# Order of the unit-2 Q/K and V projections within phase 0 on the tensor and vector engines

A Trainium2 kernel in raw Bass, reviewed for correctness before it was run.

## The reference

~~~python
import numpy as np
import jax
import jax.numpy as jnp
def _softmax(x, axis=-1):
    return jax.nn.softmax(x, axis=axis)
def _gelu(x):
    return jax.nn.gelu(x, approximate=True)
def _silu(x):
    return jax.nn.silu(x)
def _sigmoid(x):
    return jax.nn.sigmoid(x)
def _layernorm(x, axis=-1, eps=1e-05):
    m = jnp.mean(x, axis=axis, keepdims=True)
    v = jnp.var(x, axis=axis, keepdims=True)
    return (x - m) / jnp.sqrt(v + eps)
def _scatter_add(tgt, idx, src, axis=0):
    return tgt.at[idx].add(src)
def _segment_sum(src, seg, n):
    return jax.ops.segment_sum(src, seg, n)
kernel_name = 'mk_xattn_seq_d2_seqx_r8_737aa5'
def setup_inputs(seed: int=0):
    np.random.seed(seed)
    _w = jnp.asarray
    def _rec_inputs():
        import jax
        import jax.numpy as jnp
        _rk = jax.random.key(seed)
        x = 7.22e-05 + 1 * jax.random.normal(jax.random.fold_in(_rk, 1), (16, 128, 256), jnp.float32)
        _lenS = 128 - jax.random.randint(jax.random.fold_in(_rk, 7), (16,), 0, max(1, 128 // 4) + 1, jnp.int32)
        _lenS2 = 128 - jax.random.randint(jax.random.fold_in(_rk, 8), (16,), 0, max(1, 128 // 4) + 1, jnp.int32)
        _ctx_2048P = jax.random.normal(jax.random.fold_in(_rk, 11), (16, 16, 256), jnp.float32)
        _ctx_2048c = jax.random.dirichlet(jax.random.fold_in(_rk, 511), 0.3 * jnp.ones((16,), jnp.float32), (16, 128))
        _ctx_2048t = jnp.einsum('bsk,bkd->bsd', _ctx_2048c, _ctx_2048P)
        _ctx_2048t = _ctx_2048t * jax.lax.rsqrt(jnp.mean(jnp.square(_ctx_2048t)) + 1e-12) * 0.953939
        ctx_2048 = 4.13588e-05 + 0.999923 * (_ctx_2048t + 0.3 * jax.random.normal(jax.random.fold_in(_rk, 611), (16, 128, 256), jnp.float32))
        _validS = jnp.arange(128)[None, :] < _lenS[:, None]
        _validS2 = jnp.arange(128)[None, :] < _lenS2[:, None]
        _causal = jnp.tril(jnp.ones((128, 128), dtype=bool))
        mask_Bx1xSxS2_ff0 = jnp.where(jnp.ones((16, 1, 128, 128), dtype=bool), 0.0, -1000000000.0).astype(jnp.float32)
        return (x, ctx_2048, mask_Bx1xSxS2_ff0)
    x, ctx_2048, mask_Bx1xSxS2_ff0 = _rec_inputs()
    def _L0_xattn_setup():
        import jax, jax.numpy as jnp
        import numpy as np
        H = 256
        NH = 32
        KVH = 8
        HD = H // NH
        GROUPS = NH // KVH
        EPS = 1e-06
        B, L, S = (4, 128, 128)
        def _gqa_forward(hidden_state, encoder_hidden_state, encoder_attention_mask, Wq, bq, Wk, bk, Wv, bv, Wo, bo, gamma, beta):
            b, l, _ = hidden_state.shape
            s = encoder_hidden_state.shape[1]
            q = hidden_state @ Wq + bq
            k = encoder_hidden_state @ Wk + bk
            v = encoder_hidden_state @ Wv + bv
            q = q.reshape(b, l, KVH, GROUPS, HD).transpose(0, 2, 3, 1, 4)
            k = k.reshape(b, s, KVH, HD).transpose(0, 2, 1, 3)
            v = v.reshape(b, s, KVH, HD).transpose(0, 2, 1, 3)
            scale = 1.0 / jnp.sqrt(jnp.asarray(HD, q.dtype))
            scores = jnp.einsum('bkgld,bksd->bkgls', q, k) * scale
            scores = scores + encoder_attention_mask[:, :, None, :, :]
            attn = jax.nn.softmax(scores, axis=-1)
            out = jnp.einsum('bkgls,bksd->bkgld', attn, v)
            out = out.transpose(0, 3, 1, 2, 4).reshape(b, l, H)
            out = out @ Wo + bo
            x = out + hidden_state
            mu = jnp.mean(x, axis=-1, keepdims=True)
            var = jnp.var(x, axis=-1, keepdims=True)
            return (x - mu) * jax.lax.rsqrt(var + EPS) * gamma + beta
        key = jax.random.key(seed)
        ks = jax.random.split(key, 12)
        sd = 0.02
        return {'hidden_state': jax.random.normal(ks[0], (B, L, H), jnp.float32), 'encoder_hidden_state': jax.random.normal(ks[1], (B, S, H), jnp.float32), 'encoder_attention_mask': jnp.zeros((B, 1, L, S), jnp.float32), 'Wq': jax.random.normal(ks[2], (H, H), jnp.float32) * sd, 'bq': jnp.zeros((H,), jnp.float32), 'Wk': jax.random.normal(ks[3], (H, KVH * HD), jnp.float32) * sd, 'bk': jnp.zeros((KVH * HD,), jnp.float32), 'Wv': jax.random.normal(ks[4], (H, KVH * HD), jnp.float32) * sd, 'bv': jnp.zeros((KVH * HD,), jnp.float32), 'Wo': jax.random.normal(ks[5], (H, H), jnp.float32) * sd, 'bo': jnp.zeros((H,), jnp.float32), 'gamma': jnp.ones((H,), jnp.float32), 'beta': jnp.zeros((H,), jnp.float32)}
    _L0_xattn_all = _L0_xattn_setup()
    _L0_xattn_in = {k: v for k, v in _L0_xattn_all.items() if k in ('Wq', 'bq', 'Wk', 'bk', 'Wv', 'bv', 'Wo', 'bo', 'gamma', 'beta')}
    del _L0_xattn_all
    def _L1_xattn_setup():
        import jax, jax.numpy as jnp
        import numpy as np
        H = 256
        NH = 32
        KVH = 8
        HD = H // NH
        GROUPS = NH // KVH
        EPS = 1e-06
        B, L, S = (4, 128, 128)
        def _gqa_forward(hidden_state, encoder_hidden_state, encoder_attention_mask, Wq, bq, Wk, bk, Wv, bv, Wo, bo, gamma, beta):
            b, l, _ = hidden_state.shape
            s = encoder_hidden_state.shape[1]
            q = hidden_state @ Wq + bq
            k = encoder_hidden_state @ Wk + bk
            v = encoder_hidden_state @ Wv + bv
            q = q.reshape(b, l, KVH, GROUPS, HD).transpose(0, 2, 3, 1, 4)
            k = k.reshape(b, s, KVH, HD).transpose(0, 2, 1, 3)
            v = v.reshape(b, s, KVH, HD).transpose(0, 2, 1, 3)
            scale = 1.0 / jnp.sqrt(jnp.asarray(HD, q.dtype))
            scores = jnp.einsum('bkgld,bksd->bkgls', q, k) * scale
            scores = scores + encoder_attention_mask[:, :, None, :, :]
            attn = jax.nn.softmax(scores, axis=-1)
            out = jnp.einsum('bkgls,bksd->bkgld', attn, v)
            out = out.transpose(0, 3, 1, 2, 4).reshape(b, l, H)
            out = out @ Wo + bo
            x = out + hidden_state
            mu = jnp.mean(x, axis=-1, keepdims=True)
            var = jnp.var(x, axis=-1, keepdims=True)
            return (x - mu) * jax.lax.rsqrt(var + EPS) * gamma + beta
        key = jax.random.key(seed)
        ks = jax.random.split(key, 12)
        sd = 0.02
        return {'hidden_state': jax.random.normal(ks[0], (B, L, H), jnp.float32), 'encoder_hidden_state': jax.random.normal(ks[1], (B, S, H), jnp.float32), 'encoder_attention_mask': jnp.zeros((B, 1, L, S), jnp.float32), 'Wq': jax.random.normal(ks[2], (H, H), jnp.float32) * sd, 'bq': jnp.zeros((H,), jnp.float32), 'Wk': jax.random.normal(ks[3], (H, KVH * HD), jnp.float32) * sd, 'bk': jnp.zeros((KVH * HD,), jnp.float32), 'Wv': jax.random.normal(ks[4], (H, KVH * HD), jnp.float32) * sd, 'bv': jnp.zeros((KVH * HD,), jnp.float32), 'Wo': jax.random.normal(ks[5], (H, H), jnp.float32) * sd, 'bo': jnp.zeros((H,), jnp.float32), 'gamma': jnp.ones((H,), jnp.float32), 'beta': jnp.zeros((H,), jnp.float32)}
    _L1_xattn_all = _L1_xattn_setup()
    _L1_xattn_in = {k: v for k, v in _L1_xattn_all.items() if k in ('Wq', 'bq', 'Wk', 'bk', 'Wv', 'bv', 'Wo', 'bo', 'gamma', 'beta')}
    del _L1_xattn_all
    return {'x': x, 'ctx_2048': ctx_2048, 'mask_Bx1xSxS2_ff0': mask_Bx1xSxS2_ff0, 'L0_xattn_Wq': _L0_xattn_in['Wq'], 'L0_xattn_bq': _L0_xattn_in['bq'], 'L0_xattn_Wk': _L0_xattn_in['Wk'], 'L0_xattn_bk': _L0_xattn_in['bk'], 'L0_xattn_Wv': _L0_xattn_in['Wv'], 'L0_xattn_bv': _L0_xattn_in['bv'], 'L0_xattn_Wo': _L0_xattn_in['Wo'], 'L0_xattn_bo': _L0_xattn_in['bo'], 'L0_xattn_gamma': _L0_xattn_in['gamma'], 'L0_xattn_beta': _L0_xattn_in['beta'], 'L1_xattn_Wq': _L1_xattn_in['Wq'], 'L1_xattn_bq': _L1_xattn_in['bq'], 'L1_xattn_Wk': _L1_xattn_in['Wk'], 'L1_xattn_bk': _L1_xattn_in['bk'], 'L1_xattn_Wv': _L1_xattn_in['Wv'], 'L1_xattn_bv': _L1_xattn_in['bv'], 'L1_xattn_Wo': _L1_xattn_in['Wo'], 'L1_xattn_bo': _L1_xattn_in['bo'], 'L1_xattn_gamma': _L1_xattn_in['gamma'], 'L1_xattn_beta': _L1_xattn_in['beta']}
def reference(x, ctx_2048, mask_Bx1xSxS2_ff0, L0_xattn_Wq, L0_xattn_bq, L0_xattn_Wk, L0_xattn_bk, L0_xattn_Wv, L0_xattn_bv, L0_xattn_Wo, L0_xattn_bo, L0_xattn_gamma, L0_xattn_beta, L1_xattn_Wq, L1_xattn_bq, L1_xattn_Wk, L1_xattn_bk, L1_xattn_Wv, L1_xattn_bv, L1_xattn_Wo, L1_xattn_bo, L1_xattn_gamma, L1_xattn_beta):
    import jax
    import jax.numpy as jnp
    def _L0_xattn_ref(hidden_state, encoder_hidden_state, encoder_attention_mask, Wq, bq, Wk, bk, Wv, bv, Wo, bo, gamma, beta):
        import jax, jax.numpy as jnp
        import numpy as np
        H = 256
        NH = 32
        KVH = 8
        HD = H // NH
        GROUPS = NH // KVH
        EPS = 1e-06
        B, L, S = (4, 128, 128)
        def _gqa_forward(hidden_state, encoder_hidden_state, encoder_attention_mask, Wq, bq, Wk, bk, Wv, bv, Wo, bo, gamma, beta):
            b, l, _ = hidden_state.shape
            s = encoder_hidden_state.shape[1]
            q = hidden_state @ Wq + bq
            k = encoder_hidden_state @ Wk + bk
            v = encoder_hidden_state @ Wv + bv
            q = q.reshape(b, l, KVH, GROUPS, HD).transpose(0, 2, 3, 1, 4)
            k = k.reshape(b, s, KVH, HD).transpose(0, 2, 1, 3)
            v = v.reshape(b, s, KVH, HD).transpose(0, 2, 1, 3)
            scale = 1.0 / jnp.sqrt(jnp.asarray(HD, q.dtype))
            scores = jnp.einsum('bkgld,bksd->bkgls', q, k) * scale
            scores = scores + encoder_attention_mask[:, :, None, :, :]
            attn = jax.nn.softmax(scores, axis=-1)
            out = jnp.einsum('bkgls,bksd->bkgld', attn, v)
            out = out.transpose(0, 3, 1, 2, 4).reshape(b, l, H)
            out = out @ Wo + bo
            x = out + hidden_state
            mu = jnp.mean(x, axis=-1, keepdims=True)
            var = jnp.var(x, axis=-1, keepdims=True)
            return (x - mu) * jax.lax.rsqrt(var + EPS) * gamma + beta
        return _gqa_forward(hidden_state, encoder_hidden_state, encoder_attention_mask, Wq, bq, Wk, bk, Wv, bv, Wo, bo, gamma, beta)
    def _L1_xattn_ref(hidden_state, encoder_hidden_state, encoder_attention_mask, Wq, bq, Wk, bk, Wv, bv, Wo, bo, gamma, beta):
        import jax, jax.numpy as jnp
        import numpy as np
        H = 256
        NH = 32
        KVH = 8
        HD = H // NH
        GROUPS = NH // KVH
        EPS = 1e-06
        B, L, S = (4, 128, 128)
        def _gqa_forward(hidden_state, encoder_hidden_state, encoder_attention_mask, Wq, bq, Wk, bk, Wv, bv, Wo, bo, gamma, beta):
            b, l, _ = hidden_state.shape
            s = encoder_hidden_state.shape[1]
            q = hidden_state @ Wq + bq
            k = encoder_hidden_state @ Wk + bk
            v = encoder_hidden_state @ Wv + bv
            q = q.reshape(b, l, KVH, GROUPS, HD).transpose(0, 2, 3, 1, 4)
            k = k.reshape(b, s, KVH, HD).transpose(0, 2, 1, 3)
            v = v.reshape(b, s, KVH, HD).transpose(0, 2, 1, 3)
            scale = 1.0 / jnp.sqrt(jnp.asarray(HD, q.dtype))
            scores = jnp.einsum('bkgld,bksd->bkgls', q, k) * scale
            scores = scores + encoder_attention_mask[:, :, None, :, :]
            attn = jax.nn.softmax(scores, axis=-1)
            out = jnp.einsum('bkgls,bksd->bkgld', attn, v)
            out = out.transpose(0, 3, 1, 2, 4).reshape(b, l, H)
            out = out @ Wo + bo
            x = out + hidden_state
            mu = jnp.mean(x, axis=-1, keepdims=True)
            var = jnp.var(x, axis=-1, keepdims=True)
            return (x - mu) * jax.lax.rsqrt(var + EPS) * gamma + beta
        return _gqa_forward(hidden_state, encoder_hidden_state, encoder_attention_mask, Wq, bq, Wk, bk, Wv, bv, Wo, bo, gamma, beta)
    x = _L0_xattn_ref(x, ctx_2048, mask_Bx1xSxS2_ff0, L0_xattn_Wq, L0_xattn_bq, L0_xattn_Wk, L0_xattn_bk, L0_xattn_Wv, L0_xattn_bv, L0_xattn_Wo, L0_xattn_bo, L0_xattn_gamma, L0_xattn_beta)
    x = _L1_xattn_ref(x, ctx_2048, mask_Bx1xSxS2_ff0, L1_xattn_Wq, L1_xattn_bq, L1_xattn_Wk, L1_xattn_bk, L1_xattn_Wv, L1_xattn_bv, L1_xattn_Wo, L1_xattn_bo, L1_xattn_gamma, L1_xattn_beta)
    return x
_drawn_inputs = setup_inputs
def setup_inputs(seed=0):
    import zlib
    import numpy as np
    out = dict(_drawn_inputs(seed))
    spreads = {'L0_xattn_bq': (0.0, 0.8),
     'L0_xattn_bk': (0.0, 0.8),
     'L0_xattn_bv': (0.0, 0.1),
     'L0_xattn_bo': (0.0, 0.1),
     'L0_xattn_gamma': (1.0, 0.2),
     'L0_xattn_beta': (0.0, 0.1),
     'L1_xattn_bq': (0.0, 0.8),
     'L1_xattn_bk': (0.0, 0.8),
     'L1_xattn_bv': (0.0, 0.1),
     'L1_xattn_bo': (0.0, 0.1),
     'L1_xattn_gamma': (1.0, 0.2),
     'L1_xattn_beta': (0.0, 0.1)}
    factors = {'L0_xattn_Wq': 8.0, 'L0_xattn_Wk': 8.0, 'L1_xattn_Wq': 8.0, 'L1_xattn_Wk': 8.0}
    for name, (base, spread) in spreads.items():
        noise = np.random.default_rng([zlib.crc32(name.encode()), seed]).standard_normal(out[name].shape)
        drawn = base * np.exp(spread * noise) if base else spread * noise
        out[name] = jnp.asarray(drawn.astype(out[name].dtype))
    for name, factor in factors.items():
        out[name] = (out[name] * factor).astype(out[name].dtype)
    return out
~~~

## The kernel before

This version failed with a data race:

~~~text
RaceCondition: Single-core race (core 0)
READ(ctx_sb) without proper synchronization with prior op WRITE(ctx_sb) that updates inputs_loaded to 64, but this READ only waited on inputs_loaded >= 32. The prior op is SDMA packets on HWDGE queue of SP (qSPDynamicHW) engines 0,1,2,3,4,5,6,7,8,9,10,11,12,13,14,15 (#17 on engine 0).
Prior Instruction I-76 :  SP DMACopy out=[dt.float32@ctx_sb_set+512:[[1024, 128], [128, 2], [1, 128]]] in=[dt.float32@ctxT_set+65536:[[128, 128], [16384, 2], [1, 128]]] queue=qSPDynamicHW mode=Copy oob_is_err=True cce_op=AluOpType.bypass single_packet=False ant_dge_precooked=True  update:S[inputs_loaded]+=16
Current Instruction I-9653 :  PE Matmult wait:S[v_ready]>=2 out=[dt.float32@misc_bank_set:[[512, 128], [1, 128]]] in=[dt.float32@wkv_sb_set+128:[[512, 128], [1, 128]], dt.float32@ctx_sb_set+512:[[1024, 128], [1, 128]]] start_tensor_calc=True stop_tensor_calc=False tile_size=(128, 128) tile_position=(0, 0) 
~~~

~~~python
from contextlib import ExitStack
import concourse.bass as bass
import numpy as np
from concourse import mybir
F32 = mybir.dt.float32
BF16 = mybir.dt.bfloat16
I32 = mybir.dt.int32
ALU = mybir.AluOpType
ACT = mybir.ActivationFunctionType
AX = mybir.AxisListType
P = 128
LAYERS, BATCH, L, S, D = 2, 16, 128, 128, 256
HEADS, KV, HD = 32, 8, 8
GROUP = HEADS // KV
KT = D // P
UNITS = LAYERS * BATCH
PARTS = 3
TERM_ROWS = PARTS * PARTS * HD
SCORE_ROWS = 96
MAX_ROW = 96
STACK_ROWS = MAX_ROW + PARTS
RING = 4
HALF = KV // 2
KVD = KV * HD
SCALE = float(HD) ** -0.5
EPS = 1e-6
TWO_ONES = float(np.array([0x3F803F80], np.uint32).view(np.float32)[0])
LOOPS = ((0, 4, 12), (1, 20, 28))
FIRST_PHASE, LAST_PHASE = -2, UNITS + 3
def live(u):
    return not isinstance(u, int) or 0 <= u < UNITS
def place(u, layer):
    return (u // BATCH, u % BATCH) if isinstance(u, int) else (layer, u - BATCH * layer)
def total(n, first, second, layer):
    if not isinstance(n, int):
        return n * first if layer == 0 else n * second + BATCH * (first - second)
    return first * min(n, BATCH) + second * max(n - BATCH, 0)
def need(engine, sem, count):
    if not isinstance(count, int) or count > 0:
        engine.wait_ge(sem, count)
def upto(u):
    return min(u, UNITS - 1) if isinstance(u, int) else u
def walk(engine, phase, first=FIRST_PHASE):
    for layer, start, end in LOOPS:
        for t in range(first, start + 1):
            phase(0, t, None)
        with engine.Fori(start, end - RING + 1, RING) as turn:
            for step in range(1, RING + 1):
                phase(turn, step, layer)
        first = end + 1
    for t in range(first, LAST_PHASE + 1):
        phase(0, t, None)
def cross_attention(nc, x, xT, ctxT, mask, w_q, w_kv, w_o, b_q, b_k, rows, out):
    with ExitStack() as ctx:
        def sb(name, shape, dt):
            return ctx.enter_context(nc.sbuf_tensor(name, shape, dt))
        def sem(name):
            return ctx.enter_context(nc.semaphore(name))
        q_scratch = nc.dram_tensor("q_scratch", (UNITS, PARTS, P, KT * L), BF16).ap()
        k_scratch = nc.dram_tensor("k_scratch", (BATCH, PARTS, LAYERS * KVD, S), BF16).ap()
        x_sb = sb("x_sb", [P, BATCH, D], F32)
        xT_sb = sb("xT_sb", [P, KT, BATCH, L], F32)
        ctx_sb = sb("ctx_sb", [P, RING, KT, S], F32)
        mask_sb = sb("mask_sb", [P, BATCH, S], F32)
        mask_parts = sb("mask_parts", [P, RING, PARTS, S], BF16)
        wq_sb = sb("wq_sb", [P, LAYERS, KT, D], F32)
        wkv_sb = sb("wkv_sb", [P, KT, 2, LAYERS * KVD], F32)
        wo_sb = sb("wo_sb", [P, LAYERS, KT, D], F32)
        bq_sb = sb("bq_sb", [P, LAYERS, KT], F32)
        bq_scaled = sb("bq_scaled", [P, LAYERS, KT], F32)
        bk_sb = sb("bk_sb", [LAYERS * KVD, 1], F32)
        rows_sb = sb("rows_sb", [P, LAYERS, 3 * D + KVD], F32)
        identf = sb("identf", [P, P], F32)
        ident = sb("ident", [P, P], BF16)
        qT = sb("qT", [P, KT * L], F32)
        kT = sb("kT", [P, S], F32)
        q_rest = sb("q_rest", [P, KT * L], F32)
        k_rest = sb("k_rest", [P, S], F32)
        mask_now = sb("mask_now", [P, S], F32)
        zeros = sb("zeros", [P, S], F32)
        held = sb("held", [P, RING], F32)
        held_v = sb("held_v", [P, 1], F32)
        m_rest = sb("m_rest", [P, S], F32)
        q_parts = sb("q_parts", [P, 2, PARTS, KT * L], BF16)
        k_parts = sb("k_parts", [P, 2, PARTS, S], BF16)
        q_stack = sb("q_stack", [P, RING, HEADS, L], BF16)
        k_stack = sb("k_stack", [P, RING, KV, S], BF16)
        row_max = sb("row_max", [P, 2, PARTS * HEADS], F32)
        max_rest = sb("max_rest", [PARTS * HEADS, L], F32)
        max_parts = sb("max_parts", [PARTS * HEADS, 2, L], BF16)
        v_ones = sb("v_ones", [P, RING, KV, 32], F32)
        v_next = sb("v_next", [P, BATCH, KVD], F32)
        probs = sb("probs", [P, 2, KV, GROUP * L], F32)
        oT_sb = sb("oT_sb", [P, 2, GROUP * L], F32)
        recip = sb("recip", [P, 2, 16], F32)
        attn = sb("attn", [P, D], F32)
        attnT = sb("attnT", [P, KT, L], F32)
        x_bo = sb("x_bo", [P, D], F32)
        z = sb("z", [P, D], F32)
        stats = sb("stats", [P, 6], F32)
        mean_var = sb("mean_var", [P, 2], F32)
        var_eps = sb("var_eps", [P, 1], F32)
        minus_half = sb("minus_half", [P, 1], F32)
        rstd = sb("rstd", [P, 1], F32)
        normed = sb("normed", [P, D], F32)
        scaled = sb("scaled", [P, D], F32)
        y = sb("y", [P, 2, D], F32)
        mask_top = sb("mask_top", [P, 1], F32)
        mask_any = sb("mask_any", [P, 1], F32)
        mask_flag = sb("mask_flag", [P, 1], I32)
        def bank(name):
            return ctx.enter_context(nc.psum_tensor(name, [P, 512], F32))
        s_bank = [bank("s_bank0"), bank("s_bank1")]
        t_bank = [bank("t_bank0"), bank("t_bank1")]
        oT_bank = bank("oT_bank")
        o_bank = bank("o_bank")
        qk_bank = bank("qk_bank")
        misc_bank = bank("misc_bank")
        weights_loaded = sem("weights_loaded")
        biases_loaded = sem("biases_loaded")
        rows_loaded = sem("rows_loaded")
        later_weights_loaded = sem("later_weights_loaded")
        x_loaded = sem("x_loaded")
        all_masks_loaded = sem("all_masks_loaded")
        inputs_loaded = sem("inputs_loaded")
        ident_step = sem("ident_step")
        pad_step = sem("pad_step")
        q_padded = sem("q_padded")
        k_padded = sem("k_padded")
        bias_scaled = sem("bias_scaled")
        flag_step = sem("flag_step")
        flag_ready = sem("flag_ready")
        mask_step = sem("mask_step")
        qk_projected = sem("qk_projected")
        v_projected = sem("v_projected")
        qk_read = sem("qk_read")
        v_ready = sem("v_ready")
        v_next_ready = sem("v_next_ready")
        q_split = sem("q_split")
        k_split = sem("k_split")
        q_stored = sem("q_stored")
        k_stored = sem("k_stored")
        stacks_loaded = sem("stacks_loaded")
        scores_ready = sem("scores_ready")
        max_done = sem("max_done")
        max_copied = sem("max_copied")
        maxT_ready = sem("maxT_ready")
        maxT_step = sem("maxT_step")
        max_rows_loaded = sem("max_rows_loaded")
        scoresT_ready = sem("scoresT_ready")
        exp_done = sem("exp_done")
        oT_ready = sem("oT_ready")
        oT_copied = sem("oT_copied")
        o_ready = sem("o_ready")
        recip_done = sem("recip_done")
        o_normed = sem("o_normed")
        attnT_ready = sem("attnT_ready")
        attnT_copied = sem("attnT_copied")
        proj_ready = sem("proj_ready")
        x_bo_ready = sem("x_bo_ready")
        rstd_ready = sem("rstd_ready")
        norm_step = sem("norm_step")
        affine_step = sem("affine_step")
        yT_ready = sem("yT_ready")
        yT_copied = sem("yT_copied")
        y_left = sem("y_left")
        MAXT_STEPS, NORM_STEPS, MASK_STEPS = 4, 5, 5
        QK_READS = (6, 4)
        STACK_DMAS = 4
        INPUT_DMAS = 2
        DVE_SPLITS = 1
        def split(engine, f, rest, parts, step, done):
            engine.tensor_tensor(rest, f, parts[0], ALU.subtract).then_inc(step, 1)
            engine.tensor_tensor(parts[1], f, parts[0], ALU.subtract).then_inc(step, 1)
            engine.wait_ge(step, done + 2)
            engine.tensor_tensor(parts[2], rest, parts[1], ALU.subtract).then_inc(step, 1)
        def split_qk(engine, u, ru, layer):
            need(engine, qk_read, total(u, *QK_READS, layer) + 4)
            split(engine, qT[:], q_rest[:], [q_parts[:, ru % 2, n] for n in range(PARTS)], q_split, 3 * u)
            if place(u, layer)[0] == 0:
                need(engine, qk_read, total(u + 1, *QK_READS, layer))
                split(engine, kT[:], k_rest[:], [k_parts[:, ru % 2, n] for n in range(PARTS)], k_split, 3 * u)
        block = ctx.enter_context(nc.Block())
        @block.sync
        def _(sp):
            xT_d = xT.rearrange("(k p) b l -> p k b l", p=P)
            def load_inputs(b, slot, loaded):
                for to, from_ in ((xT_sb[:, :, b], xT_d[:, :, b]),
                                  (ctx_sb[:, slot], ctxT[b].rearrange("(k p) s -> p k s", p=P))):
                    sp.dma_start(to, from_).then_inc(loaded, 16)
            sp.dma_start(wq_sb[:, 0], w_q[0].rearrange("(k p) n -> p k n", p=P)).then_inc(weights_loaded, 16)
            load_inputs(0, 0, weights_loaded)
            sp.dma_start(wkv_sb[:].rearrange("p k a n -> p k (a n)"),
                         w_kv.rearrange("(k p) n -> p k n", p=P)).then_inc(weights_loaded, 16)
            sp.dma_start(bq_sb[:], b_q).then_inc(biases_loaded, 16)
            sp.dma_start(bk_sb[:], b_k).then_inc(biases_loaded, 16)
            load_inputs(1, 1, inputs_loaded)
            sp.dma_start(rows_sb[:].rearrange("p a n -> p (a n)"), rows.partition_broadcast(P)).then_inc(rows_loaded, 16)
            sp.dma_start(mask_sb[:], mask.rearrange("b o l s -> l (b o) s")).then_inc(all_masks_loaded, 16)
            def phase(turn, step, loop_layer):
                t, r = turn + step, step % RING
                def of(per, k):
                    return turn * per + per * (step + k)
                if not isinstance(turn, int):
                    for count in (of(MAXT_STEPS, 0), of(16, -1), of(KV, -RING), of(3, 3), of(1, 0),
                                  of(16 * INPUT_DMAS, 2), of(16, 0), of(2, -3), of(16, -4), of(1, -3),
                                  of(16 * STACK_DMAS, 2), of(16, 3), of(KV, 3 - RING)):
                        sp.to_reg(count)
                def load_max_rows(k):
                    need(sp, maxT_step, of(MAXT_STEPS, k + 1))
                    need(sp, max_rows_loaded, of(16, k))
                    need(sp, scoresT_ready, of(KV, k + 1 - RING))
                    sp.dma_start(q_stack[MAX_ROW:MAX_ROW + PARTS, (r + k) % RING],
                                 max_parts[:, (r + k) % 2].rearrange("p (o l) -> p o l", o=1)).then_inc(max_rows_loaded, 16)
                if live(t - 1) and not (isinstance(t, int) and t - 1 == 0):
                    load_max_rows(-1)
                u, ru = t - 4, r
                if live(u):
                    layer, b = place(u, loop_layer)
                    need(sp, affine_step, of(2, -3))
                    need(sp, y_left, of(16, -4))
                    if layer == LAYERS - 1:
                        sp.dma_start(out[b], y[:, ru % 2]).then_inc(y_left, 16)
                    else:
                        need(sp, x_bo_ready, of(1, -3))
                        sp.dma_start(x_sb[:, b], y[:, ru % 2]).then_inc(y_left, 16)
                layer, b = place(t + 3, loop_layer)
                if (not isinstance(t, int) or 2 <= t + 3) and layer == 0:
                    need(sp, qk_projected, of(1, 0))
                    need(sp, v_projected, of(1, 0))
                    need(sp, inputs_loaded, of(16 * INPUT_DMAS, 2))
                    load_inputs(b, (r + 3) % RING, inputs_loaded)
                layer, b = place(t, loop_layer)
                if live(t) and layer == 0:
                    need(sp, x_loaded, of(16, 0))
                    sp.dma_start(x_sb[:, b], x[b]).then_inc(x_loaded, 16)
                u, ru = t + 2, (r + 2) % RING
                layer, b = place(u, loop_layer)
                if live(u):
                    need(sp, q_split, of(3, 3))
                    sp.dma_start(q_scratch[u].rearrange("a p n -> p a n"), q_parts[:, ru % 2]).then_inc(q_stored, 16)
                    if layer == 0:
                        need(sp, k_split, of(3, 3))
                        sp.dma_start(k_scratch[b].rearrange("a p n -> p a n"), k_parts[:, ru % 2]
                                     ).then_inc(k_stored, 16)
                u, ru = t + 2, (r + 2) % RING
                layer, b = place(u, loop_layer)
                if isinstance(t, int) and t == 0:
                    load_max_rows(0)
                if live(u):
                    need(sp, stacks_loaded, of(16 * STACK_DMAS, 2))
                    need(sp, scoresT_ready, of(KV, 3 - RING))
                    if isinstance(u, int) and u < RING:
                        need(sp, k_padded, 1)
                        need(sp, q_padded, u + 1)
                    need(sp, q_stored, of(16, 3))
                    sp.dma_start(q_stack[0:TERM_ROWS, ru].rearrange("p h l -> p (h l)"),
                                 q_scratch[u].rearrange("a (d h) n -> (a d) (h n)", d=HD).partition_broadcast(PARTS)
                                 ).then_inc(stacks_loaded, 16)
                    if layer == 0:
                        need(sp, k_stored, of(16, 3))
                    for part in range(PARTS):
                        first = part * PARTS * HD
                        k_rows = k_scratch[b, part, layer * KVD:(layer + 1) * KVD].rearrange("(d h) n -> d (h n)", d=HD)
                        sp.dma_start(k_stack[first:first + PARTS * HD, ru].rearrange("p h l -> p (h l)"),
                                     k_rows.partition_broadcast(PARTS)).then_inc(stacks_loaded, 16)
                if isinstance(t, int) and t == 0:
                    sp.dma_start(wo_sb[:], w_o.rearrange("a (k p) n -> p a k n", p=P)).then_inc(later_weights_loaded, 16)
                    sp.dma_start(wq_sb[:, 1], w_q[1].rearrange("(k p) n -> p k n", p=P)).then_inc(later_weights_loaded, 16)
            walk(sp, phase)
            sp.wait_ge(y_left, 16 * UNITS)
            sp.wait_ge(q_stored, 16 * UNITS)
            sp.wait_ge(k_stored, 16 * BATCH)
        @block.gpsimd
        def _(pool):
            nc.gpsimd.memset(identf[:], 0.0).then_inc(ident_step, 1)
            nc.gpsimd.memset(ident[:], 0.0).then_inc(ident_step, 1)
            pool.wait_ge(ident_step, 2)
            nc.gpsimd.memset(zeros[:], 0.0).then_inc(ident_step, 1)
            nc.gpsimd.memset(minus_half[:], -0.5).then_inc(ident_step, 1)
            for m in (identf, ident):
                nc.gpsimd.affine_select(out=m[:], in_=m[:], compare_op=ALU.not_equal, fill=1.0, base=0,
                                        pattern=[[-1, P]], channel_multiplier=1).then_inc(ident_step, 1)
            for slot in range(RING):
                if slot == 0:
                    pool.wait_ge(ident_step, 6)
                else:
                    pool.wait_ge(q_padded, slot)
                nc.gpsimd.memset(q_stack[64:MAX_ROW, slot].rearrange("p h l -> p (h l)").bitcast(F32), 0.0
                                 ).then_inc(q_padded, 1)
            def flags():
                pool.wait_ge(flag_step, 1)
                nc.gpsimd.partition_all_reduce(mask_any[:], mask_top[:], P, bass.bass_isa.ReduceOp.max).then_inc(flag_step, 1)
            def hold(n):
                nc.gpsimd.tensor_tensor(held[:, n:n + 1], minus_half[:], minus_half[:], ALU.add)
            def phase(turn, step, loop_layer):
                t, r = turn + step, step % RING
                u, ru = t + 2, (r + 2) % RING
                if live(u) and not (isinstance(u, int) and u < DVE_SPLITS):
                    split_qk(pool, u, ru, loop_layer)
                u = t - 3
                if live(u):
                    layer, b = place(u, loop_layer)
                    need(pool, norm_step, NORM_STEPS * u + 4)
                    nc.gpsimd.tensor_tensor(rstd[:], var_eps[:], minus_half[:], ALU.pow).then_inc(rstd_ready, 1)
                    need(pool, norm_step, NORM_STEPS * (u + 1))
                    need(pool, affine_step, 2 * u)
                    nc.gpsimd.tensor_tensor(scaled[:], normed[:], rows_sb[:, layer, D:2 * D],
                                            ALU.mult).then_inc(affine_step, 1)
                    if not isinstance(u, int) and layer == 0 or isinstance(u, int) and u - 2 < BATCH:
                        need(pool, yT_ready, u - 1)
                    need(pool, y_left, 16 * (u - 1))
                    pool.wait_ge(affine_step, 2 * u + 1)
                    nc.gpsimd.tensor_tensor(y[:, (r - 3) % 2], scaled[:], rows_sb[:, layer, 2 * D:3 * D],
                                            ALU.add).then_inc(affine_step, 1)
                u, ru = t + 1, (r + 1) % RING
                if live(u):
                    layer, b = place(u, loop_layer)
                    need(pool, scoresT_ready, KV * (u - RING + 1))
                    need(pool, mask_step, MASK_STEPS * u)
                    hold(step % RING)
                    parts = [mask_parts[:, ru, n] for n in range(PARTS)]
                    for copy in (mask_now[:], parts[0]):
                        nc.gpsimd.tensor_tensor(copy, mask_sb[:, b], zeros[:], ALU.add).then_inc(mask_step, 1)
                    pool.wait_ge(mask_step, MASK_STEPS * u + 2)
                    split(pool, mask_now[:], m_rest[:], parts, mask_step, MASK_STEPS * u + 2)
                u = t - 2
                if live(u):
                    layer, b = place(u, loop_layer)
                    if isinstance(u, int) and u == 0:
                        pool.wait_ge(rows_loaded, 16)
                    if layer == 0:
                        need(pool, x_loaded, 16 * (u + 1))
                    need(pool, norm_step, NORM_STEPS * (u - 1) + 1)
                    hold(step % RING)
                    nc.gpsimd.tensor_tensor(x_bo[:], x_sb[:, b], rows_sb[:, layer, 0:D], ALU.add).then_inc(x_bo_ready, 1)
            pool.wait_ge(q_padded, RING)
            phase(0, FIRST_PHASE, None)
            flags()
            walk(pool, phase, FIRST_PHASE + 1)
        @block.scalar
        def _(act):
            def exp(u, ru, kv):
                need(act, scoresT_ready, KV * u + kv + 1)
                need(act, oT_ready, 2 * (u - 2) + kv // HALF + 1)
                nc.scalar.activation(probs[:, ru % 2, kv], t_bank[kv % 2][:], ACT.Exp).then_inc(exp_done, 1)
            def copy_oT(u, ru, half):
                need(act, oT_ready, 2 * u + half + 1)
                need(act, o_ready, 2 * (u - 1) + half + 1)
                nc.scalar.activation(oT_sb[:, half], oT_bank[:], ACT.Copy).then_inc(oT_copied, 1)
            def read_q(u, ru, layer, k):
                if k == 0:
                    need(act, qk_projected, u + 1)
                    need(act, q_split, 3 * u)
                    need(act, k_split, 3 * u if place(u, layer)[0] == 0 else 0)
                    need(act, q_stored, 16 * (u - 1))
                    need(act, k_stored, 16 * (u - 1) if place(u, layer)[0] == 0 else 0)
                for q in (qT[:, k * L:(k + 1) * L], q_parts[:, ru % 2, 0, k * L:(k + 1) * L]):
                    nc.scalar.activation(q, qk_bank[:, k * L:(k + 1) * L], ACT.Identity,
                                         bias=bq_scaled[:, place(u, layer)[0], k:k + 1], scale=SCALE).then_inc(qk_read, 1)
            def phase(turn, step, loop_layer):
                t, r = turn + step, step % RING
                r1, r2, ra = (r - 1) % RING, (r - 2) % RING, (r + 2) % RING
                before, last, ahead = live(t - 1), live(t - 2), live(t + 2)
                if last:
                    exp(t - 2, r2, 4)
                if ahead:
                    read_q(t + 2, ra, loop_layer, 0)
                if live(t - 3):
                    need(act, attnT_ready, t - 2)
                    need(act, proj_ready, t - 3)
                    nc.scalar.activation(attnT[:], o_bank[:, 0:D].rearrange("p (k l) -> p k l", k=KT),
                                         ACT.Copy).then_inc(attnT_copied, 1)
                if ahead:
                    read_q(t + 2, ra, loop_layer, 1)
                if last:
                    exp(t - 2, r2, 5)
                if ahead and place(t + 2, loop_layer)[0] == 0:
                    for kk in (kT[:], k_parts[:, ra % 2, 0]):
                        nc.scalar.activation(kk, qk_bank[:, D:D + S], ACT.Identity, bias=bk_sb[:, 0:1]).then_inc(qk_read, 1)
                if last:
                    copy_oT(t - 2, r2, 0)
                    exp(t - 2, r2, 6)
                    exp(t - 2, r2, 7)
                if before:
                    exp(t - 1, r1, 0)
                    exp(t - 1, r1, 1)
                if last:
                    copy_oT(t - 2, r2, 1)
                layer, b = place(t - 4, loop_layer)
                if live(t - 4) and layer == 0:
                    need(act, yT_ready, t - 3)
                    nc.scalar.activation(xT_sb[:, :, b], qk_bank[:, 0:KT * L].rearrange("p (k l) -> p k l", k=KT),
                                         ACT.Copy).then_inc(yT_copied, 1)
                if before:
                    exp(t - 1, r1, 2)
                    exp(t - 1, r1, 3)
            act.wait_ge(biases_loaded, 32)
            nc.scalar.activation(bq_scaled[:], bq_sb[:], ACT.Copy, scale=SCALE).then_inc(bias_scaled, 1)
            act.wait_ge(bias_scaled, 1)
            walk(act, phase)
        @block.vector
        def _(dve):
            def words(rows):
                return rows.rearrange("p r h l -> p (r h l)").bitcast(F32)
            nc.vector.memset(words(k_stack[64:MAX_ROW]), 0.0).then_inc(pad_step, 1)
            nc.vector.memset(words(k_stack[MAX_ROW:P]), TWO_ONES).then_inc(pad_step, 1)
            nc.vector.memset(v_ones[:], 1.0).then_inc(pad_step, 1)
            dve.wait_ge(pad_step, 3)
            nc.vector.memset(recip[:], 0.0).then_inc(k_padded, 1)
            def flags():
                dve.wait_ge(all_masks_loaded, 16)
                nc.vector.tensor_reduce(mask_top[:], mask_sb[:], AX.XY, ALU.max,
                                        apply_absolute_value=True).then_inc(flag_step, 1)
                dve.wait_ge(flag_step, 2)
                nc.vector.tensor_scalar(mask_flag[:], mask_any[:], 0.0, None, ALU.not_equal).then_inc(flag_ready, 1)
            def maximum(u, ru, kv):
                need(dve, scores_ready, KV * u + kv + 1)
                need(dve, maxT_ready, u - 1)
                nc.vector.tensor_reduce(row_max[:, ru % 2, GROUP * kv:GROUP * (kv + 1)],
                                        s_bank[kv % 2][:].rearrange("p (g s) -> p g s", g=GROUP),
                                        AX.X, ALU.max).then_inc(max_done, 1)
            def copy_max(u, ru):
                dve.wait_ge(max_done, KV * (u + 1))
                nc.vector.tensor_copy(row_max[:, ru % 2, HEADS:].rearrange("p (c h) -> p c h", h=HEADS),
                                      row_max[:, ru % 2, 0:HEADS].unsqueeze(1).broadcast_to([P, PARTS - 1, HEADS])
                                      ).then_inc(max_copied, 1)
            def max_rows(u, ru):
                m, parts = misc_bank[0:PARTS * HEADS, 0:L], max_parts[:, ru % 2]
                need(dve, maxT_ready, u + 1)
                need(dve, max_rows_loaded, 16 * (u - 1))
                nc.vector.tensor_scalar(parts, m, -1.0, None, ALU.mult).then_inc(maxT_step, 1)
                dve.wait_ge(maxT_step, MAXT_STEPS * u + 1)
                nc.vector.scalar_tensor_tensor(out=max_rest[:], in0=m, scalar=-1.0, in1=parts,
                                               op0=ALU.mult, op1=ALU.subtract).then_inc(maxT_step, 1)
                dve.wait_ge(maxT_step, MAXT_STEPS * u + 2)
                nc.vector.tensor_copy(parts[0:2 * HEADS], max_rest[0:2 * HEADS]).then_inc(maxT_step, 1)
                dve.wait_ge(maxT_step, MAXT_STEPS * u + 3)
                nc.vector.tensor_tensor(parts[0:HEADS], max_rest[0:HEADS], parts[0:HEADS], ALU.subtract
                                        ).then_inc(maxT_step, 1)
            def sums(u, half):
                need(dve, o_ready, 2 * u + half + 1)
                nc.vector.reciprocal(recip[:, half], o_bank[:].rearrange("p (n c) -> p n c", c=32)[:, :, HD]
                                     ).then_inc(recip_done, 1)
            def normalise(u, half):
                o = o_bank[:].rearrange("p (n c) -> p n c", c=32)
                dve.wait_ge(recip_done, 2 * u + half + 1)
                need(dve, attnT_ready, u)
                nc.vector.tensor_tensor(attn[:, half * P:(half + 1) * P].rearrange("p (n c) -> p n c", c=HD),
                                        o[:, :, 0:HD], recip[:, half].unsqueeze(2).broadcast_to([P, 16, HD]),
                                        ALU.mult).then_inc(o_normed, 1)
            def norm(u, part):
                done = NORM_STEPS * u + part
                if part == 0:
                    need(dve, proj_ready, u + 1)
                    need(dve, x_bo_ready, u + 1)
                    nc.vector.tensor_tensor(z[:], misc_bank[:, 0:D], x_bo[:], ALU.add).then_inc(norm_step, 1)
                if part == 1:
                    dve.wait_ge(norm_step, done)
                    nc.vector.bn_stats(stats[:], z[:]).then_inc(norm_step, 1)
                if part == 2:
                    dve.wait_ge(norm_step, done)
                    nc.vector.memset(held_v[:], 0.0)
                    nc.vector.bn_aggr(mean_var[:], stats[:]).then_inc(norm_step, 1)
                if part == 3:
                    dve.wait_ge(norm_step, done)
                    nc.vector.tensor_scalar(var_eps[:], mean_var[:, 1:2], EPS, None, ALU.add).then_inc(norm_step, 1)
                if part == 4:
                    need(dve, rstd_ready, u + 1)
                    need(dve, affine_step, 2 * u - 1)
                    nc.vector.tensor_scalar(normed[:], z[:], mean_var[:, 0:1], rstd[:, 0:1],
                                            ALU.subtract, ALU.mult).then_inc(norm_step, 1)
            def values(u, ru, layer, b):
                def heads(v):
                    return v.rearrange("p (h d) -> p h d", d=HD)
                need(dve, oT_ready, 2 * (u - RING + 1))
                if layer == 0:
                    need(dve, v_projected, u + 1)
                    bias = rows_sb[:, :, 3 * D:3 * D + KVD]
                    nc.vector.tensor_tensor(v_next[:, b], misc_bank[:, KVD:2 * KVD], bias[:, 1], ALU.add
                                            ).then_inc(v_next_ready, 1)
                    nc.vector.tensor_tensor(v_ones[:, ru, :, 0:HD], heads(misc_bank[:, 0:KVD]), heads(bias[:, 0]), ALU.add
                                            ).then_inc(v_ready, 1)
                else:
                    if isinstance(u, int) and u == BATCH:
                        need(dve, v_next_ready, BATCH)
                    nc.vector.tensor_copy(v_ones[:, ru, :, 0:HD], heads(v_next[:, b])).then_inc(v_ready, 1)
            def phase(turn, step, loop_layer):
                t, r = turn + step, step % RING
                now, before, last, norming = live(t), live(t - 1), live(t - 2), live(t - 3)
                if norming:
                    sums(t - 3, 1)
                if norming:
                    normalise(t - 3, 1)
                if now:
                    maximum(t, r, 0)
                if before:
                    max_rows(t - 1, (r - 1) % RING)
                if now:
                    maximum(t, r, 1)
                    maximum(t, r, 2)
                if norming:
                    norm(t - 3, 0)
                if now:
                    maximum(t, r, 3)
                if norming:
                    norm(t - 3, 1)
                if last:
                    sums(t - 2, 0)
                if norming:
                    norm(t - 3, 2)
                if last:
                    normalise(t - 2, 0)
                if norming:
                    norm(t - 3, 3)
                if now:
                    maximum(t, r, 4)
                    maximum(t, r, 5)
                if norming:
                    norm(t - 3, 4)
                if now:
                    maximum(t, r, 6)
                if live(t + 2):
                    values(t + 2, (r + 2) % RING, *place(t + 2, loop_layer))
                if now:
                    maximum(t, r, 7)
                    copy_max(t, r)
            dve.wait_ge(k_padded, 1)
            for u in range(DVE_SPLITS):
                split_qk(dve, u, u, None)
            dve.wait_ge(rows_loaded, 16)
            phase(0, FIRST_PHASE, None)
            flags()
            walk(dve, phase, FIRST_PHASE + 1)
        @block.tensor
        def _(pe):
            def scores(u, ru, kv, masked):
                if kv == 0:
                    if isinstance(u, int) and u < RING:
                        pe.wait_ge(q_padded, u + 1)
                    need(pe, stacks_loaded, 16 * STACK_DMAS * (u + 1))
                    if masked:
                        need(pe, mask_step, MASK_STEPS * (u + 1))
                need(pe, max_done, KV * u + kv - 1)
                for g in range(GROUP):
                    mm = nc.tensor.matmul(s_bank[kv % 2][:, g * S:(g + 1) * S],
                                          q_stack[0:SCORE_ROWS, ru, GROUP * kv + g], k_stack[0:SCORE_ROWS, ru, kv],
                                          start=(g == 0), stop=(g == GROUP - 1 and not masked), skip_group_check=True)
                if masked:
                    for n in range(PARTS):
                        mm = nc.tensor.matmul(s_bank[kv % 2][:].rearrange("p (g s) -> p g s", g=GROUP), ident[:],
                                              mask_parts[:, ru, n:n + 1].broadcast_to([P, GROUP, S]),
                                              start=False, stop=(n == PARTS - 1), skip_group_check=True)
                mm.then_inc(scores_ready, 1)
            def scoresT(u, ru, kv, masked):
                if kv == 0:
                    need(pe, max_rows_loaded, 16 * (u + 1))
                need(pe, exp_done, KV * u + kv - 1)
                mm = nc.tensor.matmul(t_bank[kv % 2][:], k_stack[0:STACK_ROWS, ru, kv],
                                      q_stack[0:STACK_ROWS, ru, GROUP * kv:GROUP * (kv + 1)],
                                      start=True, stop=not masked)
                if masked:
                    for n in range(PARTS):
                        mm = nc.tensor.matmul(t_bank[kv % 2][:].rearrange("p (g l) -> p g l", g=GROUP),
                                              mask_parts[:, ru, n], ident[:].unsqueeze(1).broadcast_to([P, GROUP, L]),
                                              start=False, stop=(n == PARTS - 1))
                mm.then_inc(scoresT_ready, 1)
            def project_v(u, ru):
                if not isinstance(u, int) or u >= 5:
                    need(pe, norm_step, NORM_STEPS * (u - 5) + 1)
                elif u >= 3:
                    need(pe, maxT_step, MAXT_STEPS * (u - 3) + 2)
                else:
                    need(pe, v_ready, u)
                for k in range(KT):
                    mm = nc.tensor.matmul(misc_bank[:, 0:LAYERS * KVD], ctx_sb[:, ru, k], wkv_sb[:, k, 1],
                                          start=(k == 0), stop=(k == KT - 1))
                mm.then_inc(v_projected, 1)
            def project_qk(u, ru, layer, b):
                if isinstance(u, int):
                    need(pe, yT_copied, min(u - 6, BATCH))
                    need(pe, qk_read, total(u, *QK_READS, None))
                elif layer == 0:
                    need(pe, yT_copied, u - 6)
                else:
                    need(pe, qk_read, total(u, *QK_READS, layer))
                if isinstance(u, int) and u == 0:
                    pe.wait_ge(weights_loaded, 64)
                if isinstance(u, int) and u == BATCH:
                    pe.wait_ge(later_weights_loaded, 32)
                if layer == 0:
                    need(pe, inputs_loaded, 16 * INPUT_DMAS * u)
                for n in range(KT):
                    for k in range(KT):
                        mm = nc.tensor.matmul(qk_bank[:, n * L:(n + 1) * L], wq_sb[:, layer, k, n * P:(n + 1) * P],
                                              xT_sb[:, k, b],
                                              start=(n == 0 and k == 0), stop=(k == KT - 1), skip_group_check=True)
                if layer == 0:
                    for k in range(KT):
                        mm = nc.tensor.matmul(qk_bank[:, D:D + S], wkv_sb[:, k, 0], ctx_sb[:, ru, k],
                                              start=False, stop=(k == KT - 1), skip_group_check=True)
                mm.then_inc(qk_projected, 1)
            def transpose_max(u, ru, layer):
                need(pe, max_copied, u + 1)
                if not isinstance(u, int) and layer == 0 or isinstance(u, int) and u + 2 < BATCH:
                    need(pe, v_ready, u + 3)
                else:
                    need(pe, norm_step, NORM_STEPS * (u - 3) + 1)
                nc.tensor.transpose(misc_bank[0:PARTS * HEADS, 0:L], row_max[:, ru % 2],
                                    identf[:]).then_inc(maxT_ready, 1)
            def probs_v(u, ru, half):
                need(pe, exp_done, KV * u + HALF * (half + 1))
                need(pe, oT_copied, 2 * u + half)
                for j in range(HALF):
                    kv = half * HALF + j
                    mm = nc.tensor.matmul(oT_bank[32 * j:32 * (j + 1)], v_ones[:, ru, kv], probs[:, ru % 2, kv],
                                          start=True, stop=True)
                mm.then_inc(oT_ready, 1)
            def transpose_o(u, half):
                need(pe, oT_copied, 2 * u + half + 1)
                if half == 1:
                    need(pe, o_normed, 2 * u + 1)
                else:
                    need(pe, attnT_copied, u)
                for g in range(GROUP):
                    mm = nc.tensor.transpose(o_bank[:, g * P:(g + 1) * P], oT_sb[:, half, g * L:(g + 1) * L], identf[:])
                mm.then_inc(o_ready, 1)
            def transpose_attn(u):
                need(pe, o_normed, 2 * (u + 1))
                for k in range(KT):
                    mm = nc.tensor.transpose(o_bank[:, k * L:(k + 1) * L], attn[:, k * P:(k + 1) * P], identf[:])
                mm.then_inc(attnT_ready, 1)
            def project_out(u, layer):
                need(pe, attnT_copied, u + 1)
                if isinstance(u, int) and u == 0:
                    pe.wait_ge(later_weights_loaded, 32)
                need(pe, maxT_step, MAXT_STEPS * upto(u + 2) + 2)
                if isinstance(u, int):
                    need(pe, norm_step, NORM_STEPS * (u - 1) + 1)
                for k in range(KT):
                    mm = nc.tensor.matmul(misc_bank[:, 0:D], attnT[:, k], wo_sb[:, layer, k],
                                          start=(k == 0), stop=(k == KT - 1))
                mm.then_inc(proj_ready, 1)
            def transpose_y(u, ru, layer):
                need(pe, affine_step, 2 * (u + 1))
                need(pe, qk_read, total(u + 7, *QK_READS, layer))
                for k in range(KT):
                    mm = nc.tensor.transpose(qk_bank[:, k * L:(k + 1) * L], y[:, ru % 2, k * P:(k + 1) * P], identf[:])
                mm.then_inc(yT_ready, 1)
            def phase(turn, step, loop_layer, masked):
                t, r = turn + step, step % RING
                r1, r2, r3 = (r - 1) % RING, (r - 2) % RING, (r - 3) % RING
                if isinstance(t, int) and t == 0:
                    pe.wait_ge(k_padded, 1)
                now, before, last = live(t), live(t - 1), live(t - 2)
                ahead, ra, (layer_ahead, b_ahead) = live(t + 2), (r + 2) % RING, place(t + 2, loop_layer)
                if now:
                    scores(t, r, 0, masked)
                if last:
                    scoresT(t - 2, r2, 4, masked)
                first = isinstance(t, int) and t == 0
                if ahead and not first:
                    project_qk(t + 2, ra, layer_ahead, b_ahead)
                if before:
                    transpose_max(t - 1, r1, loop_layer)
                if now:
                    scores(t, r, 1, masked)
                if last:
                    scoresT(t - 2, r2, 5, masked)
                if live(t - 3):
                    transpose_attn(t - 3)
                if last:
                    probs_v(t - 2, r2, 0)
                if now:
                    scores(t, r, 2, masked)
                if last:
                    scoresT(t - 2, r2, 6, masked)
                if live(t - 3):
                    project_out(t - 3, place(t - 3, loop_layer)[0])
                if now:
                    scores(t, r, 3, masked)
                if last:
                    scoresT(t - 2, r2, 7, masked)
                    transpose_o(t - 2, 0)
                if now:
                    scores(t, r, 4, masked)
                if before:
                    scoresT(t - 1, r1, 0, masked)
                if ahead and layer_ahead == 0:
                    project_v(t + 2, ra)
                if now:
                    scores(t, r, 5, masked)
                if before:
                    scoresT(t - 1, r1, 1, masked)
                if last:
                    probs_v(t - 2, r2, 1)
                if now:
                    scores(t, r, 6, masked)
                if first:
                    project_qk(t + 2, ra, layer_ahead, b_ahead)
                if before:
                    scoresT(t - 1, r1, 2, masked)
                if live(t - 4) and place(t - 4, loop_layer)[0] == 0:
                    transpose_y(t - 4, r, loop_layer)
                if now:
                    scores(t, r, 7, masked)
                if before:
                    scoresT(t - 1, r1, 3, masked)
                if last:
                    transpose_o(t - 2, 1)
            pe.wait_ge(ident_step, 6)
            for t in range(FIRST_PHASE, 0):
                phase(0, t, None, False)
            pe.wait_ge(flag_ready, 1)
            any_mask = pe.value_load(mask_flag[0:1, 0:1])
            with pe.If(any_mask):
                walk(pe, lambda turn, step, layer: phase(turn, step, layer, True), 0)
            with pe.Else():
                walk(pe, lambda turn, step, layer: phase(turn, step, layer, False), 0)
def kernel(**inputs):
    import concourse.bacc as bacc
    from concourse.bass_utils import run_bass_kernel_spmd
    def both(name):
        return [np.asarray(inputs[f"L{n}_xattn_{name}"]) for n in range(LAYERS)]
    q_order = np.arange(D).reshape(HEADS // 2, 2, HD).transpose(1, 2, 0).reshape(-1)
    k_order = np.arange(KVD).reshape(KV, HD).T.reshape(-1)
    o_order = np.arange(D).reshape(2, HALF, GROUP, HD).transpose(0, 2, 1, 3).reshape(-1)
    x, context = np.asarray(inputs["x"]), np.asarray(inputs["ctx_2048"])
    arrays = {
        "x": x,
        "xT": x.transpose(2, 0, 1),
        "ctxT": context.transpose(0, 2, 1),
        "mask": np.asarray(inputs["mask_Bx1xSxS2_ff0"]),
        "w_q": np.stack([w[:, q_order] for w in both("Wq")]),
        "w_kv": np.concatenate([w[:, k_order] for w in both("Wk")] + both("Wv"), axis=1),
        "w_o": np.stack([w[o_order] for w in both("Wo")]),
        "b_q": np.stack([b[q_order].reshape(KT, P) for b in both("bq")]).transpose(2, 0, 1),
        "b_k": np.concatenate([b[k_order] for b in both("bk")])[:, None],
        "rows": np.stack([np.concatenate(r) for r in zip(both("bo"), both("gamma"), both("beta"), both("bv"))]),
    }
    arrays["rows"] = arrays["rows"].reshape(-1)
    nc = bacc.Bacc("TRN2", target_bir_lowering=False, num_devices=1)
    arrays = {name: np.ascontiguousarray(a) for name, a in arrays.items()}
    args = [nc.dram_tensor(name, a.shape, mybir.dt.from_np(a.dtype), kind="ExternalInput").ap()
            for name, a in arrays.items()]
    result = nc.dram_tensor("result", (BATCH, L, D), F32, kind="ExternalOutput").ap()
    cross_attention(nc, *args, result)
    done = run_bass_kernel_spmd(nc, [arrays], core_ids=[0])
    return done.results[0]["result"]
~~~

## The change

In phase 0 the tensor engine should run all eight score groups of unit 0 first, and only then project Q, K and V for unit 2, so that the first scores are not held up by the loading of unit 2's inputs. `project_v(2)` moves behind `project_qk(2)`, whose wait on `inputs_loaded` covers the context slot that both read. On the vector engine `values(2)` moves behind the last maximum and `copy_max` of unit 0, to match the new order. All other phases keep their order.

~~~diff
--- before.py
+++ after.py
@@ -517,15 +517,18 @@
                     maximum(t, r, 4)
                     maximum(t, r, 5)
                 if norming:
                     norm(t - 3, 4)
+                first = isinstance(t, int) and t == 0
                 if now:
                     maximum(t, r, 6)
-                if live(t + 2):
+                if live(t + 2) and not first:
                     values(t + 2, (r + 2) % RING, *place(t + 2, loop_layer))
                 if now:
                     maximum(t, r, 7)
                     copy_max(t, r)
+                if first:
+                    values(t + 2, (r + 2) % RING, *place(t + 2, loop_layer))
             dve.wait_ge(k_padded, 1)
             for u in range(DVE_SPLITS):
                 split_qk(dve, u, u, None)
             dve.wait_ge(rows_loaded, 16)
@@ -685,9 +688,9 @@
                 if now:
                     scores(t, r, 4, masked)
                 if before:
                     scoresT(t - 1, r1, 0, masked)
-                if ahead and layer_ahead == 0:
+                if ahead and layer_ahead == 0 and not first:
                     project_v(t + 2, ra)
                 if now:
                     scores(t, r, 5, masked)
                 if before:
@@ -695,16 +698,17 @@
                 if last:
                     probs_v(t - 2, r2, 1)
                 if now:
                     scores(t, r, 6, masked)
-                if first:
-                    project_qk(t + 2, ra, layer_ahead, b_ahead)
                 if before:
                     scoresT(t - 1, r1, 2, masked)
                 if live(t - 4) and place(t - 4, loop_layer)[0] == 0:
                     transpose_y(t - 4, r, loop_layer)
                 if now:
                     scores(t, r, 7, masked)
+                if first:
+                    project_qk(t + 2, ra, layer_ahead, b_ahead)
+                    project_v(t + 2, ra)
                 if before:
                     scoresT(t - 1, r1, 3, masked)
                 if last:
                     transpose_o(t - 2, 1)
~~~

## The check

The check is the build for the chip, then a run in the instruction-level simulator with its race detector on. The run must end, and the outputs must be finite and agree with the reference within bounds. The ways it can end:

A. it passes
B. a data race: two accesses to the same memory (SBUF, PSUM or DRAM) that nothing orders, a PSUM bank conflict among them
C. a semaphore race: a wait that different increments can meet, or an increment or clear that is not ordered with a wait and can change what the wait sees
D. deadlock or hang: instructions wait on each other for ever, whether the build finds the cycle, the simulator stops, or the run times out
E. NaN or inf turns up in an output or on the way
F. wrong values: finite, but they differ from the reference by more than the check allows
G. a read of memory that was never written or still holds another tile's data, or an access out of bounds
H. the build refuses the kernel: no space, an operand or instruction that the hardware rules do not allow, or a check of the builder such as low-precision accumulation
I. the chip stops the program with an error

## The review, before the run

**The reported race, `ctx_sb` slot 2.** SP writes it in phase -1: `t + 3 = 2`, slot `(3 + 3) % 4 = 2`, after waiting for `inputs_loaded` 32. The two DMAs take the count to 64. On PE, `project_qk(2)` waits `16 * INPUT_DMAS * u` = 64. `project_v(2)` now follows it directly on the same in-order queue, so its read is covered. The load of batch 3 goes to slot 3 and is issued only after 64 is reached, so no later increment can satisfy that wait early. Slot 0 is reloaded in SP phase 1 after `qk_projected` and `v_projected` reach 1. In every other phase `project_qk(t+2)` still precedes `project_v(t+2)`.

**Deadlock in phase 0.** PE runs scores 0 to 7, then `project_qk(2)`, then `project_v(2)`.
- `scores(0, 7)` needs `max_done` 6, which DVE reaches from maxima 0 to 5. None of these waits on a projection of unit 2.
- `scores(0, 0)` needs `stacks_loaded` 64 from SP phase -2, and `mask_step` 5 from Pool phase -1 if masked.
- `project_qk(2)` needs `qk_read` 12, from ACT phases -2 and -1. Its `yT_copied` count is negative and skipped.
- `project_v(2)` needs `v_ready` 2, from `values(0)` and `values(1)`.
- DVE does maximum 7 and `copy_max`, then waits for `v_projected` 3. PE can reach that without those two steps.
- ACT and Pool wait in phase 0 for unit 2 (`qk_projected` 3, then `qk_read` 16 and 18). Nothing PE needs before `project_qk(2)` comes from those instructions.
- SP waits for `q_split` 9, then in `load_max_rows(0)` for `maxT_step` 4, which DVE reaches in phase 1. That needs `scores(1, 0)` (stacks 128, issued in SP phase -1), `project_qk(3)` (`inputs_loaded` 96, issued earlier in SP phase 0, and `qk_read` 18) and `transpose_max(0)`. The chain closes without a cycle.

**`misc_bank`.** This deserves the least trust, since V projections, max transposes and output projections share it.
- `project_v(2)` overwrites it only after `v_ready` 2, the last read by `values(1)`.
- `transpose_max(0)` in phase 1 waits `v_ready` 3, which `values(2)` now gives at the end of DVE phase 0. It also waits `max_copied` 1, given just before.
- `project_v(3)` waits `maxT_step` 2, after both DVE reads of the transposed maxima. `project_v(5)` waits `norm_step` 1, after `project_out(0)` has been read.
- `v_next` is read before the instruction that increments `v_ready`, so both DVE reads are behind that count.

**`qk_bank`.** Unit 1's six ACT reads are complete at `qk_read` 12. `project_qk(3)` waits 18. Later `transpose_y(u)` waits `total(u + 7, ...)`, and `project_qk` then waits `yT_copied`. Consistent.

**Loops.** `first` is `isinstance(t, int) and t == 0`, so it is false for register phases. The Fori bodies emit the same order as before. Each unit 0 to 15 still gets exactly one `project_v` and one `values`, so the `v_projected`, `v_ready` and `v_next_ready` totals do not change. Both branches of `pe.If` use the same `phase`.

**Buffers reused later.**
- `v_ones` is guarded by `oT_ready`.
- `y` is guarded by `yT_ready` and `y_left`.
- `x_sb` writeback waits `x_bo_ready`, and its layer-1 read is covered by Pool's earlier `y_left` wait.
- `mask_parts` waits for `scoresT_ready` of unit u-4.
- `q_parts` and `k_parts` wait on the stores of unit u-2.

**Semaphore mixing.** `q_split` is incremented by DVE for unit 0 and by Pool afterwards. Pool's unit 1 starts only after ACT has seen `q_split` 3. The DMA groups sharing a semaphore are waited for at their full totals.

**Layouts, space, numerics.** No operand, tile or dtype changes. The head order (`q_order`, `(a d) (h n)`), the nine partial products in 72 rows, the zero padding to 96 and the ones at rows 96 to 98 agree with one another. The first `start` matmul on `qk_bank` clears the bank for the other column groups, and skipped group checks cover the shared bank.

What remains is an unchanged later ordering that the earlier run stopped too soon to show.

Chances: A 0.87, B 0.06, C 0.01, D 0.03, E 0.005, F 0.01, G 0.005, H 0.005, I 0.005.

Forecast: A

## The result

The version passed the check.

## Why

**`ctx_sb` slot 2.** The earlier run decides this place. Its message names a PE matmul that waits on `v_ready` 2, writes `misc_bank`, and reads `ctx_sb_set+512` and `wkv_sb_set+128`. With rows of 1024 and 512 elements these are slot 2 and the V half at k = 0, so the reader is `project_v(2)`. The writer is SP's load of batch 2, which takes `inputs_loaded` to 64, while PE had only waited for 32.

`project_v` has no wait of its own on `inputs_loaded`. It relies on `need(pe, inputs_loaded, 16 * INPUT_DMAS * u)` in `project_qk`, standing earlier on the same queue. In the earlier version, phase 0 had put `project_qk(2)` after `scores(t, r, 6, masked)` but left `project_v(2)` after group 4. Now both stand after group 7, with `project_qk` first, so the wait for 64 comes before the read. By reading, swapping the two lines, or moving `project_qk` alone, would bring the same race back.

The count of 64 cannot be met early. SP waits for `inputs_loaded` 64 itself before it issues the pair for batch 3.

**`misc_bank`.** `project_v(2)` overwrites the bank only after `need(pe, v_ready, u)`, which is 2, so `values(1)` has read it. The next writer is `transpose_max(0)` in phase 1. It waits for `v_ready` 3 through `need(pe, v_ready, u + 3)`, which `values(2)` gives at the end of DVE phase 0. Had the move dropped `values(2)` at t = 0, that count would stay at 2 and PE would stop there.

**No cycle in phase 0.** In code order PE runs all eight score groups, then `project_qk(2)`, then `project_v(2)`. `scores(0, 7)` needs `max_done` 6, from maxima 0 to 5. DVE waits for `v_projected` 3 only after maximum 7 and `copy_max`, and PE can reach that count without those two steps.

By reading, the DVE move is not needed for correctness. With `values(2)` left between maxima 6 and 7, PE could still finish group 7 and both projections. Not run.

**Phase 1.** `scores(1, 0)` needs `max_done` 7, the stacks that SP issued in phase -1 and, in the masked branch, `mask_step` 10. Pool gives that count in phase 0 after splitting unit 2, which needs `qk_read` 16 and 18. Those counts follow from `project_qk(2)`, which stands before phase 1 on PE, so no cycle forms. SP waits for `maxT_step` 4 in `load_max_rows(0)` only after issuing batch 3, which `project_qk(3)` needs.

**Counts.** `first` is false for every register phase, so the loop bodies keep their order. At t = 0 the guarded call is skipped and the moved call runs, so each of units 0 to 15 still gets one `project_v` and one `values`. The moved call has no layer guard, but unit 2 is always in layer 0.

**What the evidence leaves open.** The two runs differ in the PE move and the DVE move together, so neither was tested alone. The mask input is all zeros, so `mask_flag` is 0 and `pe.Else()` is the branch executed. The masked branch is not run with these inputs; its order rests on reading. Nothing shown says whether the new order is faster.

## On a chip

No chip run is shown, so timing and the real arrival of the loads remain open. The Trainium skill's page "PSUM — Partial Sum Buffer" says that two engines in one bank and quadrant at once raise an error instead of stalling; by the code, the waits quoted above keep PE and DVE apart in `misc_bank` around `project_v(2)`. The masked branch would need its own run with a nonzero mask.

## The review in hindsight

The forecast was right. The step that decided it was the first: `project_v(2)` "now follows it directly on the same in-order queue, so its read is covered", together with the check that no later increment can meet the wait for 64 early. The deadlock trace then gave real counts for the main waits in phase 0.

Three small points remain. The sentence "`v_next` is read before the instruction that increments `v_ready`" names the wrong buffer: `v_next` is written there, and what is read is columns 64 to 127 of `misc_bank`, the second half of the V projection. The conclusion about the two DVE reads stands. In the chain for `maxT_step` 4 the review lists the needs of `scores(1, 0)` without `mask_step` 10, which the masked branch has. It also says that both branches use the same `phase` without noting that the zero mask leaves one branch unexecuted. None of these changes the result.

## What to carry to other kernels

When an operation is moved on an in-order queue, list the waits it performed for the instructions after it; a later reader may have no wait of its own on that buffer. Move the reader along, behind the wait, or give it its own wait. Then recount the semaphores that the moved pair raises, and trace each engine at least to the next user of the shared PSUM bank to look for a cycle.
